# Gated cross-attention with rotary K/V, pipelined with hand-placed semaphores over 64 row tiles, followed by a dense eight-expert feed-forward pass

A Trainium2 kernel in raw Bass, reviewed for correctness before it was run.

## The reference

~~~python
import numpy as np
import jax
import jax.numpy as jnp
def _softmax(x, axis=-1):
    return jax.nn.softmax(x, axis=axis)
def _gelu(x):
    return jax.nn.gelu(x, approximate=True)
def _silu(x):
    return jax.nn.silu(x)
def _sigmoid(x):
    return jax.nn.sigmoid(x)
def _layernorm(x, axis=-1, eps=1e-05):
    m = jnp.mean(x, axis=axis, keepdims=True)
    v = jnp.var(x, axis=axis, keepdims=True)
    return (x - m) / jnp.sqrt(v + eps)
def _scatter_add(tgt, idx, src, axis=0):
    return tgt.at[idx].add(src)
def _segment_sum(src, seg, n):
    return jax.ops.segment_sum(src, seg, n)
kernel_name = 'mk_flamingo_gated_d1_seqx_r8_8a1ce5'
def setup_inputs(seed: int=0):
    np.random.seed(seed)
    _w = jnp.asarray
    def _rec_inputs():
        import jax
        import jax.numpy as jnp
        _rk = jax.random.key(seed)
        x = -0.0002928 + 1 * jax.random.normal(jax.random.fold_in(_rk, 1), (128, 64, 128), jnp.float32)
        _lenS = 64 - jax.random.randint(jax.random.fold_in(_rk, 7), (128,), 0, max(1, 64 // 4) + 1, jnp.int32)
        _lenS2 = 64 - jax.random.randint(jax.random.fold_in(_rk, 8), (128,), 0, max(1, 64 // 4) + 1, jnp.int32)
        _ctx_1024P = jax.random.normal(jax.random.fold_in(_rk, 11), (128, 16, 128), jnp.float32)
        _ctx_1024c = jax.random.dirichlet(jax.random.fold_in(_rk, 511), 0.3 * jnp.ones((16,), jnp.float32), (128, 64))
        _ctx_1024t = jnp.einsum('bsk,bkd->bsd', _ctx_1024c, _ctx_1024P)
        _ctx_1024t = _ctx_1024t * jax.lax.rsqrt(jnp.mean(jnp.square(_ctx_1024t)) + 1e-12) * 0.953939
        ctx_1024 = -1.39393e-06 + 0.999914 * (_ctx_1024t + 0.3 * jax.random.normal(jax.random.fold_in(_rk, 611), (128, 64, 128), jnp.float32))
        _g = jax.random.normal(jax.random.fold_in(_rk, 9001), (2, 1), jnp.float32)
        _g = jnp.sign(_g) * jnp.maximum(jnp.abs(_g), 1.0) + (_g == 0) * 1.0
        g_xattn = _g[0]
        g_ffn = _g[1]
        return (x, ctx_1024, g_xattn, g_ffn)
    x, ctx_1024, g_xattn, g_ffn = _rec_inputs()
    def _L0_xattn_setup():
        import jax, jax.numpy as jnp
        import numpy as np
        D_MODEL = 128
        N_HEADS = 16
        BATCH = 2
        SEQ = 256
        def _rope(x):
            d = x.shape[-1]
            half = d // 2
            seq = x.shape[-2]
            pos = jnp.arange(seq, dtype=jnp.float32)
            theta = 1.0 / 10000.0 ** (2.0 * jnp.arange(half, dtype=jnp.float32) / d)
            ang = pos[:, None] * theta[None, :]
            sin, cos = (jnp.sin(ang), jnp.cos(ang))
            x1 = x[..., 0::2]
            x2 = x[..., 1::2]
            r1 = x1 * cos - x2 * sin
            r2 = x1 * sin + x2 * cos
            return jnp.stack([r1, r2], axis=-1).reshape(x.shape)
        key = jax.random.key(seed)
        ks = jax.random.split(key, 8)
        s = 1.0 / np.sqrt(D_MODEL)
        return {'q': jax.random.normal(ks[0], (BATCH, SEQ, D_MODEL), jnp.float32), 'k': jax.random.normal(ks[1], (BATCH, SEQ, D_MODEL), jnp.float32), 'v': jax.random.normal(ks[2], (BATCH, SEQ, D_MODEL), jnp.float32), 'Wq': jax.random.normal(ks[3], (D_MODEL, D_MODEL), jnp.float32) * s, 'Wk': jax.random.normal(ks[4], (D_MODEL, D_MODEL), jnp.float32) * s, 'Wv': jax.random.normal(ks[5], (D_MODEL, D_MODEL), jnp.float32) * s, 'Wp': jax.random.normal(ks[6], (D_MODEL, D_MODEL), jnp.float32) * s, 'bp': jax.random.normal(ks[7], (D_MODEL,), jnp.float32) * s}
    _L0_xattn_all = _L0_xattn_setup()
    _L0_xattn_in = {k: v for k, v in _L0_xattn_all.items() if k in ('Wq', 'Wk', 'Wv', 'Wp', 'bp')}
    del _L0_xattn_all
    def _L0_ffn_setup():
        import jax, jax.numpy as jnp
        import numpy as np
        NUM_EXPERTS = 8
        TOP_K = 2
        key = jax.random.key(seed)
        ks = jax.random.split(key, 5)
        B, L, E, H, N = (2, 256, 128, 256, NUM_EXPERTS)
        return {'x': jax.random.normal(ks[0], (B, L, E), dtype=jnp.float32), 'gate_kernel': jax.random.normal(ks[1], (E, N), dtype=jnp.float32) / np.sqrt(E), 'w0_kernel': jax.random.normal(ks[2], (N, E, H), dtype=jnp.float32) / np.sqrt(E), 'w1_kernel': jax.random.normal(ks[3], (N, E, H), dtype=jnp.float32) / np.sqrt(E), 'wo_kernel': jax.random.normal(ks[4], (N, H, E), dtype=jnp.float32) / np.sqrt(H)}
    _L0_ffn_all = _L0_ffn_setup()
    _L0_ffn_in = {k: v for k, v in _L0_ffn_all.items() if k in ('gate_kernel', 'w0_kernel', 'w1_kernel', 'wo_kernel')}
    del _L0_ffn_all
    return {'x': x, 'ctx_1024': ctx_1024, 'g_xattn': g_xattn, 'g_ffn': g_ffn, 'L0_xattn_Wq': _L0_xattn_in['Wq'], 'L0_xattn_Wk': _L0_xattn_in['Wk'], 'L0_xattn_Wv': _L0_xattn_in['Wv'], 'L0_xattn_Wp': _L0_xattn_in['Wp'], 'L0_xattn_bp': _L0_xattn_in['bp'], 'L0_ffn_gate_kernel': _L0_ffn_in['gate_kernel'], 'L0_ffn_w0_kernel': _L0_ffn_in['w0_kernel'], 'L0_ffn_w1_kernel': _L0_ffn_in['w1_kernel'], 'L0_ffn_wo_kernel': _L0_ffn_in['wo_kernel']}
def reference(x, ctx_1024, g_xattn, g_ffn, L0_xattn_Wq, L0_xattn_Wk, L0_xattn_Wv, L0_xattn_Wp, L0_xattn_bp, L0_ffn_gate_kernel, L0_ffn_w0_kernel, L0_ffn_w1_kernel, L0_ffn_wo_kernel):
    import jax
    import jax.numpy as jnp
    def _L0_xattn_ref(q, k, v, Wq, Wk, Wv, Wp, bp):
        import jax, jax.numpy as jnp
        import numpy as np
        D_MODEL = 128
        N_HEADS = 16
        BATCH = 2
        SEQ = 256
        def _rope(x):
            d = x.shape[-1]
            half = d // 2
            seq = x.shape[-2]
            pos = jnp.arange(seq, dtype=jnp.float32)
            theta = 1.0 / 10000.0 ** (2.0 * jnp.arange(half, dtype=jnp.float32) / d)
            ang = pos[:, None] * theta[None, :]
            sin, cos = (jnp.sin(ang), jnp.cos(ang))
            x1 = x[..., 0::2]
            x2 = x[..., 1::2]
            r1 = x1 * cos - x2 * sin
            r2 = x1 * sin + x2 * cos
            return jnp.stack([r1, r2], axis=-1).reshape(x.shape)
        h = N_HEADS
        b, s, d = q.shape
        dh = d // h
        qp = q @ Wq.T
        kp = k @ Wk.T
        vp = v @ Wv.T
        kp = _rope(kp)
        vp = _rope(vp)
        qh = qp.reshape(b, s, h, dh).transpose(0, 2, 1, 3)
        kh = kp.reshape(b, s, h, dh).transpose(0, 2, 1, 3)
        vh = vp.reshape(b, s, h, dh).transpose(0, 2, 1, 3)
        scores = jnp.einsum('bhqd,bhkd->bhqk', qh, kh) / jnp.sqrt(jnp.float32(dh))
        weights = jax.nn.softmax(scores, axis=-1)
        ctx = jnp.einsum('bhqk,bhkd->bhqd', weights, vh)
        ctx = ctx.transpose(0, 2, 1, 3).reshape(b, s, d)
        return ctx @ Wp.T + bp
    def _L0_ffn_ref(x, gate_kernel, w0_kernel, w1_kernel, wo_kernel):
        import jax, jax.numpy as jnp
        import numpy as np
        NUM_EXPERTS = 8
        TOP_K = 2
        B, L, E = x.shape
        gate_logits = jnp.einsum('ble,en->bln', x, gate_kernel)
        top_k_weights, top_k_indices = jax.lax.top_k(gate_logits, TOP_K)
        softmax_probs = jax.nn.softmax(top_k_weights.astype(jnp.float32), axis=-1)
        weights = jnp.zeros_like(gate_logits)
        b_idx = jnp.arange(B)[:, None, None]
        l_idx = jnp.arange(L)[:, None]
        weights = weights.at[b_idx, l_idx, top_k_indices].set(softmax_probs)
        layer_w0 = jnp.einsum('ble,neh->blnh', x, w0_kernel)
        layer_w1 = jnp.einsum('ble,neh->blnh', x, w1_kernel)
        layer_mult = jax.nn.silu(layer_w0) * layer_w1
        intermediate = jnp.einsum('blnh,nhe->blne', layer_mult, wo_kernel)
        output = jnp.einsum('blne,bln->ble', intermediate, weights)
        return output
    x = x + jnp.tanh(g_xattn[0]) * _L0_xattn_ref(_layernorm(x, axis=-1), ctx_1024, ctx_1024, L0_xattn_Wq, L0_xattn_Wk, L0_xattn_Wv, L0_xattn_Wp, L0_xattn_bp)
    x = x + jnp.tanh(g_ffn[0]) * _L0_ffn_ref(_layernorm(x, axis=-1), L0_ffn_gate_kernel, L0_ffn_w0_kernel, L0_ffn_w1_kernel, L0_ffn_wo_kernel)
    return x
_drawn_inputs = setup_inputs
def setup_inputs(seed=0):
    import zlib
    import numpy as np
    out = dict(_drawn_inputs(seed))
    spreads = {}
    factors = {}
    for name, (base, spread) in spreads.items():
        noise = np.random.default_rng([zlib.crc32(name.encode()), seed]).standard_normal(out[name].shape)
        drawn = base * np.exp(spread * noise) if base else spread * noise
        out[name] = jnp.asarray(drawn.astype(out[name].dtype))
    for name, factor in factors.items():
        out[name] = (out[name] * factor).astype(out[name].dtype)
    return out
~~~

## The kernel

A first version; none has passed the check yet.

The kernel computes the whole Flamingo block in fp32 on one core, keeping the residual `xres` and the transposed second layernorm `zT` in SBUF for all 64 tiles of 128 rows. Attention runs as a software pipeline in which each engine walks the same step order. The steady part is a hardware loop of four steps, and its semaphore targets are computed from the tile number. Heads are separated by masking Q into `qblk` and placing K block-wise in `kfull`; a ones column in `v9` gives the softmax denominator from the same matmul as the numerator. A second block builds top-2 weights for all tiles, evaluates every expert and adds the weighted results into the residual.

~~~python
from contextlib import ExitStack
import concourse.bass as bass
from concourse import mybir
F32 = mybir.dt.float32
U32 = mybir.dt.uint32
ALU = mybir.AluOpType
ACT = mybir.ActivationFunctionType
AX_X = mybir.AxisListType.X
P = 128
NB, S, D = 128, 64, 128
H, DH = 16, 8
NT = NB * S // P
PAIRS = H // 2
E, HID = 8, 256
EPS = 1e-5
SCALE = float(DH) ** -0.5
VW = 2 * (DH + 1)
VPAD = 64
VROW = (PAIRS - 1) * VW + VPAD
OROW = 192
FIRST, LAST = -4, NT + 1
STEADY = 5
TURNS = (NT - 4 - STEADY) // 4
class Tile:
    def __init__(self, val, mod):
        self.val, self.mod = val, mod
    def buf(self, n):
        return self.mod % n
    def __add__(self, n):
        return Tile(self.val + n, self.mod + n)
def at_step(step, off):
    turn, u = step
    if turn is None:
        return Tile(u + off, u + off) if 0 <= u + off < NT else None
    return Tile(4 * turn + (STEADY + u + off), STEADY + u + off)
def pipeline(eng, body):
    for t in range(FIRST, STEADY):
        body((None, t))
    with eng.Fori(0, TURNS) as turn:
        for u in range(4):
            body((turn, u))
    for t in range(STEADY + 4 * TURNS, LAST + 1):
        body((None, t))
def wait_for(eng, sem, t, back=0, per=1, part=None):
    v = per * (t.val - back) + (per if part is None else part + 1)
    if isinstance(v, int) and v <= 0:
        return
    eng.wait_ge(sem, v)
def carry(eng):
    eng.nop(nofuse=True)
def flamingo_block(nc, A, out):
    with ExitStack() as ctx:
        def sb(name, shape, dt=F32):
            return ctx.enter_context(nc.sbuf_tensor(name, shape, dt))
        def ps(name):
            return ctx.enter_context(nc.psum_tensor(name, [P, 512], F32))
        def sem(name):
            return ctx.enter_context(nc.semaphore(name))
        xres = sb("xres", [P, NT, D])
        cring = sb("cring", [P, 4, D])
        zT = sb("zT", [P, NT, P])
        ident = sb("ident", [P, P])
        wnat = sb("wnat", [P, 4, D])
        wT = sb("wT", [P, 4, D])
        wperm = sb("wperm", [P, D])
        cosT = sb("cosT", [P, D])
        sinT = sb("sinT", [P, D])
        hmask = sb("hmask", [P, 4])
        gcol = sb("gcol", [P, 2])
        tg = sb("tg", [P, 2])
        bp = sb("bp", [P, D])
        bpg = sb("bpg", [P, D])
        mhalf = sb("mhalf", [P, 1])
        gatew = sb("gatew", [P, D])
        w0 = sb("w0", [P, E, HID])
        w1 = sb("w1", [P, E, HID])
        wo = sb("wo", [P, E, 2, D])
        st1, st2 = sb("st1", [P, 2, 6]), sb("st2", [P, 2, 6])
        mv1, mv2 = sb("mv1", [P, 2, 2]), sb("mv2", [P, 2, 2])
        ve1, ve2 = sb("ve1", [P, 2, 1]), sb("ve2", [P, 2, 1])
        rs1, rs2 = sb("rs1", [P, 2, 1]), sb("rs2", [P, 2, 1])
        xn = sb("xn", [P, 2, D])
        xcT = sb("xcT", [P, 2, 2 * D])
        ropA = sb("ropA", [P, 2, 2 * D])
        ropB = sb("ropB", [P, 2, 2 * D])
        kr = sb("kr", [P, 2, D])
        qblk = sb("qblk", [P, 2, 2, 4, S])
        kfull = sb("kfull", [P, 2, 4, D])
        v9 = sb("v9", [P, 4, 2, VROW])
        sx = sb("sx", [P, 2, 512])
        ex = sb("ex", [P, 2, 2, 512])
        mx = sb("mx", [P, 2, PAIRS])
        pT = sb("pT", [P, 2, 2, 512])
        rden = sb("rden", [S, 2, 2 * PAIRS])
        on = sb("on", [P, 2, D])
        oT = sb("oT", [P, 2, D])
        zn = sb("zn", [P, 2, D])
        zTs = sb("zTs", [P, 2, D])
        lg = sb("lg", [P, NT, E])
        psS = [ps("psS0"), ps("psS1")]
        psP = [ps("psP0"), ps("psP1")]
        psX = ps("psX")
        psK = ps("psK")
        psO = ps("psO")
        psG = ps("psG")
        weights_in, experts_in, tiles_in = sem("weights_in"), sem("experts_in"), sem("tiles_in")
        ident_ready, zero_ready, ones_ready = sem("ident_ready"), sem("zero_ready"), sem("ones_ready")
        wp_ready = sem("wp_ready")
        wT_ps, wT_sb, tanh_ready, bias_ready, half_ready = sem("wT_ps"), sem("wT_sb"), sem("tanh_ready"), sem("bias_ready"), sem("half_ready")
        st1_done, mv1_done, ve1_done, rs1_done = sem("st1_done"), sem("mv1_done"), sem("ve1_done"), sem("rs1_done")
        xn_done, xb_done, xc_ps, xc_sb = sem("xn_done"), sem("xb_done"), sem("xc_ps"), sem("xc_sb")
        q_ps, kv_ps, q_sb, rope_done = sem("q_ps"), sem("kv_ps"), sem("q_sb"), sem("rope_done")
        kr_done, v9_done, kT_ps, kT_sb = sem("kr_done"), sem("v9_done"), sem("kT_ps"), sem("kT_sb")
        s_ps, mx_done, sub_done, exp_done = sem("s_ps"), sem("mx_done"), sem("sub_done"), sem("exp_done")
        p_ps, p_sb, pv_ps, rden_done, on_done = sem("p_ps"), sem("p_sb"), sem("pv_ps"), sem("rden_done"), sem("on_done")
        oT_ps, oT_sb, attn_ps, x1_done = sem("oT_ps"), sem("oT_sb"), sem("attn_ps"), sem("x1_done")
        st2_done, mv2_done, ve2_done, rs2_done = sem("st2_done"), sem("mv2_done"), sem("ve2_done"), sem("rs2_done")
        zn_done, z_ps, z_sb, lg_ps, lg_sb = sem("zn_done"), sem("z_ps"), sem("z_sb"), sem("lg_ps"), sem("lg_sb")
        x_d = A["x"].rearrange("b s d -> (b s) d").rearrange("(t p) d -> p t d", p=P)
        c_d = A["ctx_1024"].rearrange("b s d -> (b s) d").rearrange("(t p) d -> p t d", p=P)
        o_d = out.rearrange("b s d -> (b s) d").rearrange("(t p) d -> p t d", p=P)
        def one(ap, t):
            return ap[:, t.val, :] if isinstance(t.val, int) else ap[:, bass.ds(t.val, 1), :].squeeze(1)
        with nc.Block() as block:
            @block.sync
            def _(sp):
                for n, w in enumerate(("L0_xattn_Wq", "L0_xattn_Wk", "L0_xattn_Wv", "L0_xattn_Wp")):
                    sp.dma_start(wnat[:, n, :], A[w]).then_inc(weights_in, 16)
                sp.dma_start(cosT[:, :], A["rope_cos"]).then_inc(weights_in, 16)
                sp.dma_start(sinT[:, :], A["rope_sin"]).then_inc(weights_in, 16)
                sp.dma_start(hmask[:, :], A["head_mask"]).then_inc(weights_in, 16)
                sp.dma_start(gcol[:, 0:1], A["g_xattn"].unsqueeze(0).broadcast_to([P, 1])).then_inc(weights_in, 16)
                sp.dma_start(gcol[:, 1:2], A["g_ffn"].unsqueeze(0).broadcast_to([P, 1])).then_inc(weights_in, 16)
                sp.dma_start(bp[:, :], A["L0_xattn_bp"].unsqueeze(0).broadcast_to([P, D])).then_inc(weights_in, 16)
                sp.wait_ge(zero_ready, 4)
                sp.dma_start(gatew[:, 0:E], A["L0_ffn_gate_kernel"]).then_inc(weights_in, 16)
                def load(t):
                    wait_for(sp, tiles_in, t, back=1, per=32)
                    carry(sp)
                    wait_for(sp, xc_ps, t, back=4)
                    carry(sp)
                    sp.dma_start(one(xres, t), one(x_d, t)).then_inc(tiles_in, 16)
                    sp.dma_start(cring[:, t.buf(4), :], one(c_d, t)).then_inc(tiles_in, 16)
                for t in range(4):
                    load(Tile(t, t))
                with sp.Fori(1, NT // 4) as turn:
                    for u in range(4):
                        load(Tile(4 * turn + u, u))
                sp.dma_start(w0[:, :, :], A["L0_ffn_w0_kernel"].rearrange("e d h -> d e h")).then_inc(experts_in, 16)
                sp.dma_start(w1[:, :, :], A["L0_ffn_w1_kernel"].rearrange("e d h -> d e h")).then_inc(experts_in, 16)
                for e in range(E):
                    sp.dma_start(wo[:, e, :, :], A["L0_ffn_wo_kernel"][e].rearrange("(k h) d -> h k d", k=2)).then_inc(experts_in, 16)
            @block.tensor
            def _(pe):
                pe.wait_ge(weights_in, 16 * 11)
                pe.wait_ge(ident_ready, 2)
                pe.wait_ge(wp_ready, 2)
                for n in range(4):
                    last = pe.transpose(psS[0][:, n * D:(n + 1) * D], wnat[:, n, :] if n < 3 else wperm[:, :], ident[:, :])
                last.then_inc(wT_ps, 1)
                pe.wait_ge(wT_sb, 2)
                pe.wait_ge(ones_ready, 1)
                def step(s):
                    if t := at_step(s, 1):
                        wait_for(pe, kT_sb, t)
                        wait_for(pe, q_sb, t)
                        for b in range(2):
                            wait_for(pe, sub_done, t, back=1, per=2, part=b)
                            for jp in range(2):
                                last = pe.matmul(psS[b][:, jp * 256:(jp + 1) * 256],
                                                 qblk[:, t.buf(2), b, 2 * jp:2 * jp + 2, :].rearrange("p j q -> p (j q)"),
                                                 kfull[:, t.buf(2), :, b * S:(b + 1) * S], start=True, stop=True)
                            last.then_inc(s_ps, 1)
                    if t := at_step(s, -1):
                        wait_for(pe, oT_sb, t)
                        wait_for(pe, lg_sb, t, back=1)
                        pe.matmul(psG[:, 0:D], oT[:, t.buf(2), :], wT[:, 3, :], start=True, stop=True).then_inc(attn_ps, 1)
                    if t := at_step(s, 0):
                        for b in range(2):
                            wait_for(pe, exp_done, t, per=2, part=b)
                            wait_for(pe, p_sb, t, back=1, per=2, part=b)
                            for n in range(4):
                                last = pe.transpose(psP[b][:, n * P:(n + 1) * P],
                                                    ex[:, t.buf(2), b, n * P:(n + 1) * P], ident[:, :])
                            last.then_inc(p_ps, 1)
                    if t := at_step(s, 2):
                        wait_for(pe, kr_done, t)
                        pe.transpose(psK[:, 256:384], kr[:, t.buf(2), :], ident[:, :]).then_inc(kT_ps, 1)
                    if t := at_step(s, 3):
                        wait_for(pe, xn_done, t)
                        wait_for(pe, tiles_in, t, per=32)
                        wait_for(pe, q_sb, t, back=1)
                        pe.transpose(psX[:, 0:P], xn[:, t.buf(2), :], ident[:, :])
                        pe.transpose(psX[:, P:2 * P], cring[:, t.buf(4), :], ident[:, :]).then_inc(xc_ps, 1)
                    if t := at_step(s, 0):
                        wait_for(pe, v9_done, t, per=4)
                        wait_for(pe, oT_sb, t, back=1)
                        for b in range(2):
                            wait_for(pe, p_sb, t, per=2, part=b)
                            for n in range(PAIRS):
                                g, jp, hp = n // 4, n // 2 % 2, n % 2
                                o = (2 * jp + g) * P + hp * S
                                last = pe.matmul(psO[0:S, b * OROW + n * VW:b * OROW + n * VW + VPAD],
                                                 pT[:, t.buf(2), b, o:o + S],
                                                 v9[:, t.buf(4), b, n * VW:n * VW + VPAD], start=True, stop=True)
                        last.then_inc(pv_ps, 1)
                    if t := at_step(s, 3):
                        wait_for(pe, xc_sb, t)
                        pe.matmul(psX[:, 2 * P:3 * P], wT[:, 0, :], xcT[:, t.buf(2), 0:P], start=True, stop=True).then_inc(q_ps, 1)
                        wait_for(pe, kT_sb, t, back=1)
                        pe.matmul(psK[:, 0:2 * D], xcT[:, t.buf(2), P:2 * P], wT[:, 1:3, :], start=True, stop=True).then_inc(kv_ps, 1)
                    if t := at_step(s, -1):
                        wait_for(pe, zn_done, t)
                        pe.transpose(psG[:, P:2 * P], zn[:, t.buf(2), :], ident[:, :]).then_inc(z_ps, 1)
                    if t := at_step(s, 0):
                        wait_for(pe, on_done, t, per=2)
                        pe.transpose(psO[:, 384:512], on[:, t.buf(2), :], ident[:, :]).then_inc(oT_ps, 1)
                    if t := at_step(s, -1):
                        wait_for(pe, z_sb, t, per=2)
                        pe.matmul(psG[:, 256:384], zTs[:, t.buf(2), :], gatew[:, :], start=True, stop=True).then_inc(lg_ps, 1)
                pipeline(pe, step)
            @block.scalar
            def _(act):
                act.wait_ge(weights_in, 16 * 11)
                nc.scalar.activation(tg[:, :], gcol[:, :], ACT.Tanh).then_inc(tanh_ready, 1)
                act.wait_ge(wT_ps, 1)
                nc.scalar.copy(wT[:, 0:3, :], psS[0][:, 0:3 * D].rearrange("p (a b) -> p a b", a=3)).then_inc(wT_sb, 1)
                act.wait_ge(tanh_ready, 1)
                nc.scalar.activation(wT[:, 3, :], psS[0][:, 3 * D:4 * D], ACT.Copy, scale=tg[:, 0:1]).then_inc(wT_sb, 1)
                act.wait_ge(zero_ready, 4)
                def step(s):
                    if t := at_step(s, -1):
                        wait_for(act, oT_ps, t)
                        wait_for(act, attn_ps, t, back=2)
                        nc.scalar.copy(oT[:, t.buf(2), :], psO[:, 384:512]).then_inc(oT_sb, 1)
                    if t := at_step(s, 0):
                        for b in range(2):
                            wait_for(act, p_ps, t, per=2, part=b)
                            wait_for(act, pv_ps, t, back=2)
                            nc.scalar.copy(pT[:, t.buf(2), b, :], psP[b][:, :]).then_inc(p_sb, 1)
                    if t := at_step(s, 2):
                        wait_for(act, kT_ps, t)
                        wait_for(act, s_ps, t, back=2, per=2)
                        for g in range(4):
                            r = slice(32 * g, 32 * g + 32)
                            last = nc.scalar.copy(kfull[r, t.buf(2), g, :], psK[r, 256:384])
                        last.then_inc(kT_sb, 1)
                    if t := at_step(s, 3):
                        wait_for(act, xc_ps, t)
                        wait_for(act, kv_ps, t, back=2)
                        nc.scalar.copy(xcT[:, t.buf(2), :], psX[:, 0:2 * P]).then_inc(xc_sb, 1)
                    if t := at_step(s, 1):
                        for b in range(2):
                            wait_for(act, sub_done, t, per=2, part=b)
                            wait_for(act, p_ps, t, back=2, per=2)
                            nc.scalar.activation(ex[:, t.buf(2), b, :], sx[:, b, :], ACT.Exp, scale=SCALE).then_inc(exp_done, 1)
                    if t := at_step(s, -1):
                        wait_for(act, z_ps, t)
                        wait_for(act, lg_ps, t, back=2)
                        nc.scalar.copy(zTs[:, t.buf(2), :], psG[:, P:2 * P]).then_inc(z_sb, 1)
                        nc.scalar.copy(one(zT, t), psG[:, P:2 * P]).then_inc(z_sb, 1)
                pipeline(act, step)
            @block.vector
            def _(dve):
                nc.vector.memset(kfull[:, :, :, :], 0.0).then_inc(zero_ready, 1)
                nc.vector.memset(v9[:, :, :, :], 0.0).then_inc(zero_ready, 1)
                nc.vector.memset(gatew[:, :], 0.0).then_inc(zero_ready, 1)
                nc.vector.memset(mhalf[:, :], -0.5).then_inc(zero_ready, 1)
                dve.wait_ge(zero_ready, 4)
                ones = v9[:, :, :, 0:PAIRS * VW].rearrange("p u b (n w) -> p (u b) n w", w=VW)
                nc.vector.memset(ones[0:S, :, :, DH], 1.0)
                nc.vector.memset(ones[S:P, :, :, VW - 1], 1.0).then_inc(ones_ready, 1)
                dve.wait_ge(weights_in, 16 * 11)
                for g in range(2):
                    nc.vector.tensor_copy(wperm[:, g * 64:(g + 1) * 64].rearrange("p (r c w) -> p r c w", r=4, c=2),
                                          wnat[:, 3, g * 64:(g + 1) * 64].rearrange("p (c r w) -> p r c w", r=4, c=2)).then_inc(wp_ready, 1)
                dve.wait_ge(tanh_ready, 1)
                nc.vector.tensor_scalar(bpg[:, :], bp[:, :], tg[:, 0:1], None, ALU.mult).then_inc(bias_ready, 1)
                def step(s):
                    if t := at_step(s, -2):
                        wait_for(dve, lg_ps, t)
                        nc.vector.tensor_copy(one(lg, t), psG[:, 256:256 + E]).then_inc(lg_sb, 1)
                    if t := at_step(s, 2):
                        wait_for(dve, kv_ps, t)
                        wait_for(dve, kr_done, t, back=2)
                        wait_for(dve, v9_done, t, back=2, per=4)
                        kv = psK[:, 0:2 * D].rearrange("p (a f) -> p a f", a=2)
                        cs = cosT[:, :].unsqueeze(1).broadcast_to([P, 2, D])
                        nc.vector.tensor_tensor(ropA[:, t.buf(2), :].rearrange("p (a f) -> p a f", a=2), kv, cs, ALU.mult)
                        swapped = psK[:, 0:2 * D].rearrange("p (a f o) -> p a f o", a=2, o=2)[:, :, :, ::-1]
                        sn = sinT[:, :].rearrange("p (f o) -> p f o", o=2).unsqueeze(1).broadcast_to([P, 2, D // 2, 2])
                        nc.vector.tensor_tensor(ropB[:, t.buf(2), :].rearrange("p (a f o) -> p a f o", a=2, o=2),
                                                swapped, sn, ALU.mult).then_inc(rope_done, 1)
                        wait_for(dve, q_ps, t)
                        wait_for(dve, s_ps, t, back=2, per=2)
                        nc.vector.tensor_tensor(qblk[:, t.buf(2), :, :, :],
                                                psX[:, 2 * P:3 * P].rearrange("p (b q) -> p b q", b=2).unsqueeze(2).broadcast_to([P, 2, 4, S]),
                                                hmask[:, :].unsqueeze(1).unsqueeze(3).broadcast_to([P, 2, 4, S]),
                                                ALU.mult).then_inc(q_sb, 1)
                    if t := at_step(s, 4):
                        wait_for(dve, tiles_in, t, per=32)
                        wait_for(dve, mv1_done, t, back=2)
                        carry(dve)
                        nc.vector.bn_stats(st1[:, t.buf(2), :], one(xres, t)).then_inc(st1_done, 1)
                        wait_for(dve, st1_done, t)
                        wait_for(dve, ve1_done, t, back=2)
                        carry(dve)
                        nc.vector.bn_aggr(mv1[:, t.buf(2), :], st1[:, t.buf(2), :]).then_inc(mv1_done, 1)
                    def softmax_in(b):
                        if t := at_step(s, 1):
                            sc = psS[b][:, :].rearrange("p (n k) -> p n k", k=S)
                            wait_for(dve, s_ps, t, per=2, part=b)
                            nc.vector.tensor_reduce(mx[:, b, :], sc, AX_X, ALU.max).then_inc(mx_done, 1)
                            wait_for(dve, mx_done, t, per=2, part=b)
                            wait_for(dve, exp_done, t, back=1, per=2, part=b)
                            nc.vector.tensor_tensor(sx[:, b, :].rearrange("p (n k) -> p n k", k=S), sc,
                                                    mx[:, b, :].unsqueeze(2).broadcast_to([P, PAIRS, S]),
                                                    ALU.subtract).then_inc(sub_done, 1)
                    softmax_in(0)
                    if t := at_step(s, -1):
                        wait_for(dve, attn_ps, t)
                        wait_for(dve, xb_done, t)
                        nc.vector.tensor_tensor(one(xres, t), psG[:, 0:D], one(xres, t), ALU.add).then_inc(x1_done, 1)
                        wait_for(dve, x1_done, t)
                        carry(dve)
                        nc.vector.bn_stats(st2[:, t.buf(2), :], one(xres, t)).then_inc(st2_done, 1)
                        wait_for(dve, st2_done, t)
                        carry(dve)
                        nc.vector.bn_aggr(mv2[:, t.buf(2), :], st2[:, t.buf(2), :]).then_inc(mv2_done, 1)
                    softmax_in(1)
                    if t := at_step(s, 4):
                        wait_for(dve, rs1_done, t)
                        wait_for(dve, xc_ps, t, back=2)
                        nc.vector.tensor_scalar(xn[:, t.buf(2), :], one(xres, t), mv1[:, t.buf(2), 0:1],
                                                rs1[:, t.buf(2), :], ALU.subtract, ALU.mult).then_inc(xn_done, 1)
                    if t := at_step(s, -1):
                        wait_for(dve, rs2_done, t)
                        wait_for(dve, z_ps, t, back=2)
                        nc.vector.tensor_scalar(zn[:, t.buf(2), :], one(xres, t), mv2[:, t.buf(2), 0:1],
                                                rs2[:, t.buf(2), :], ALU.subtract, ALU.mult).then_inc(zn_done, 1)
                    if t := at_step(s, 0):
                        wait_for(dve, pv_ps, t)
                        wait_for(dve, oT_ps, t, back=2)
                        o = psO[0:S, 0:2 * OROW].rearrange("p (b c) -> p b c", b=2)[:, :, 0:PAIRS * VW] \
                            .rearrange("p b (h w) -> p b h w", w=DH + 1)
                        nc.vector.reciprocal(rden[:, :, :], o[:, :, :, DH]).then_inc(rden_done, 1)
                        wait_for(dve, rden_done, t)
                        for b in range(2):
                            nc.vector.tensor_tensor(on[b * S:(b + 1) * S, t.buf(2), :].rearrange("p (h w) -> p h w", w=DH),
                                                    o[:, b, :, 0:DH],
                                                    rden[:, b, :].unsqueeze(2).broadcast_to([S, H, DH]),
                                                    ALU.mult).then_inc(on_done, 1)
                pipeline(dve, step)
            @block.gpsimd
            def _(pool):
                nc.gpsimd.memset(ident[:, :], 0.0).then_inc(ident_ready, 1)
                pool.wait_ge(ident_ready, 1)
                nc.gpsimd.affine_select(out=ident[:, :], in_=ident[:, :], compare_op=ALU.not_equal, fill=1.0, base=0,
                                        pattern=[[-1, P]], channel_multiplier=1).then_inc(ident_ready, 1)
                pool.wait_ge(zero_ready, 4)
                pool.wait_ge(ones_ready, 1)
                pool.wait_ge(bias_ready, 1)
                def rstd(t, mv, ve, rs, mv_done, ve_done, rs_done, used, per):
                    wait_for(pool, mv_done, t)
                    carry(pool)
                    nc.gpsimd.tensor_scalar(ve[:, t.buf(2), :], mv[:, t.buf(2), 1:2], EPS, None, ALU.add).then_inc(ve_done, 1)
                    wait_for(pool, ve_done, t)
                    wait_for(pool, used, t, back=2, per=per)
                    nc.gpsimd.tensor_tensor(rs[:, t.buf(2), :], ve[:, t.buf(2), :], mhalf[:, :], ALU.pow).then_inc(rs_done, 1)
                def step(s):
                    if t := at_step(s, 2):
                        wait_for(pool, rope_done, t)
                        wait_for(pool, kT_ps, t, back=2)
                        nc.gpsimd.tensor_tensor(kr[:, t.buf(2), :], ropA[:, t.buf(2), 0:D], ropB[:, t.buf(2), 0:D],
                                                ALU.add).then_inc(kr_done, 1)
                    if t := at_step(s, 4):
                        rstd(t, mv1, ve1, rs1, mv1_done, ve1_done, rs1_done, xn_done, 1)
                        wait_for(pool, rs1_done, t)
                    if t := at_step(s, 2):
                        wait_for(pool, pv_ps, t, back=4)
                        for n, (b, c) in enumerate(((0, 0), (0, 1), (1, 0), (1, 1))):
                            src = [r[b * S:(b + 1) * S, t.buf(2), D:2 * D]
                                   .rearrange("p (g c r w) -> p g c r w", g=2, c=2, w=DH)[:, :, c, :, :] for r in (ropA, ropB)]
                            dst = v9[c * S:(c + 1) * S, t.buf(4), b, 0:PAIRS * VW] \
                                .rearrange("p (g r c w) -> p g r c w", g=2, c=2, w=DH + 1)[:, :, :, c, 0:DH]
                            if n >= 1:
                                wait_for(pool, v9_done, t, per=4, part=n - 1)
                            nc.gpsimd.tensor_tensor(dst, src[0], src[1], ALU.add).then_inc(v9_done, 1)
                        wait_for(pool, v9_done, t, per=4)
                    if t := at_step(s, -1):
                        rstd(t, mv2, ve2, rs2, mv2_done, ve2_done, rs2_done, zn_done, 1)
                    if t := at_step(s, 3):
                        wait_for(pool, xn_done, t)
                        nc.gpsimd.tensor_tensor(one(xres, t), one(xres, t), bpg[:, :], ALU.add).then_inc(xb_done, 1)
                pipeline(pool, step)
        feed_forward_dense(nc, ctx, sb, sem, xres, zT, lg, tg, w0, w1, wo, psS + psP, psO, psG, experts_in, o_d)
def feed_forward_dense(nc, ctx, sb, sem, xres, zT, lg, tg, w0, w1, wo, banks, psY0, psY1, experts_in, o_d):
    top, idx = sb("top", [P, NT, 8]), sb("idx", [P, NT, 8], U32)
    idf = sb("idf", [P, NT, 2])
    iot = sb("iot", [P, E])
    pr = sb("pr", [P, NT, 3])
    oh = sb("oh", [P, NT, E])
    wgt = sb("wgt", [P, NT, E])
    hs = sb("hs", [P, 2, 256])
    hT = sb("hT", [P, 2, 2, P])
    gate_step, exp2_done, iota_done = sem("gate_step"), sem("exp2_done"), sem("iota_done")
    h_ps, silu_done, h_sb, y_ps, y_done, out_done = sem("h_ps"), sem("silu_done"), sem("h_sb"), sem("y_ps"), sem("y_done"), sem("out_done")
    psY = [psY0, psY1]
    with nc.Block() as block:
        @block.gpsimd
        def _(pool):
            nc.gpsimd.iota(iot[:, :], pattern=[[1, E]], base=0, channel_multiplier=0,
                           allow_small_or_imprecise_dtypes=True).then_inc(iota_done, 1)
        @block.scalar
        def _(act):
            act.wait_ge(gate_step, 4)
            nc.scalar.activation(pr[:, :, 0], pr[:, :, 2], ACT.Exp).then_inc(exp2_done, 1)
            with act.Fori(0, NT) as t:
                for e in range(E):
                    act.wait_ge(h_ps, E * t + e + 1)
                    if e >= 2:
                        act.wait_ge(h_sb, E * t + e - 1)
                    nc.scalar.activation(hs[:, e % 2, :], banks[e % 4][:, 0:256], ACT.Silu).then_inc(silu_done, 1)
        @block.tensor
        def _(pe):
            pe.wait_ge(experts_in, 16 * (2 + E))
            pe.wait_ge(gate_step, 8)
            with pe.Fori(0, NT) as t:
                z = zT[:, bass.ds(t, 1), :].squeeze(1)
                def up(e):
                    if e >= 4:
                        pe.wait_ge(h_sb, E * t + e - 3)
                    for w, o in ((w0, 0), (w1, 256)):
                        for k in range(2):
                            last = pe.matmul(banks[e % 4][:, o + k * P:o + (k + 1) * P], w[:, e, k * P:(k + 1) * P], z, start=True, stop=True)
                    last.then_inc(h_ps, 1)
                def down(e):
                    pe.wait_ge(h_sb, E * t + e + 1)
                    if e >= 2:
                        pe.wait_ge(y_done, E * t + e - 1)
                    for k in range(2):
                        last = pe.matmul(psY[e % 2][:, 0:D], hT[:, e % 2, k, :], wo[:, e, k, :], start=(k == 0), stop=(k == 1))
                    last.then_inc(y_ps, 1)
                up(0)
                for e in range(1, E):
                    up(e)
                    down(e - 1)
                down(E - 1)
                pe.wait_ge(y_done, E * t + E)
        @block.vector
        def _(dve):
            for t in range(NT):
                nc.vector.max(top[:, t, :], lg[:, t, :])
            last = nc.vector.memset(wgt[:, :, :], 0.0)
            last.then_inc(gate_step, 1)
            dve.wait_ge(gate_step, 1)
            for t in range(NT):
                last = nc.vector.max_index(idx[:, t, :], top[:, t, :], lg[:, t, :])
            last.then_inc(gate_step, 1)
            dve.wait_ge(gate_step, 2)
            nc.vector.tensor_copy(idf[:, :, :], idx[:, :, 0:2]).then_inc(gate_step, 1)
            nc.vector.tensor_tensor(pr[:, :, 2], top[:, :, 1], top[:, :, 0], ALU.subtract).then_inc(gate_step, 1)
            dve.wait_ge(exp2_done, 1)
            nc.vector.tensor_scalar(pr[:, :, 2], pr[:, :, 0], 1.0, None, ALU.add).then_inc(gate_step, 1)
            dve.wait_ge(gate_step, 5)
            nc.vector.reciprocal(pr[:, :, 1], pr[:, :, 2]).then_inc(gate_step, 1)
            dve.wait_ge(gate_step, 6)
            nc.vector.tensor_scalar(pr[:, :, 1], pr[:, :, 1], tg[:, 1:2], None, ALU.mult).then_inc(gate_step, 1)
            dve.wait_ge(gate_step, 7)
            nc.vector.tensor_tensor(pr[:, :, 0], pr[:, :, 1], pr[:, :, 0], ALU.mult).then_inc(gate_step, 1)
            dve.wait_ge(gate_step, 8)
            dve.wait_ge(iota_done, 1)
            n = 8
            for j, c in ((0, 1), (1, 0)):
                nc.vector.tensor_tensor(oh[:, :, :], iot[:, :].unsqueeze(1).broadcast_to([P, NT, E]),
                                        idf[:, :, j:j + 1].broadcast_to([P, NT, E]), ALU.is_equal).then_inc(gate_step, 1)
                n += 1
                dve.wait_ge(gate_step, n)
                nc.vector.tensor_tensor(oh[:, :, :], oh[:, :, :], pr[:, :, c:c + 1].broadcast_to([P, NT, E]), ALU.mult).then_inc(gate_step, 1)
                n += 1
                dve.wait_ge(gate_step, n)
                nc.vector.tensor_tensor(wgt[:, :, :], wgt[:, :, :], oh[:, :, :], ALU.add).then_inc(gate_step, 1)
                n += 1
                dve.wait_ge(gate_step, n)
            with dve.Fori(0, NT) as t:
                x1 = xres[:, bass.ds(t, 1), :].squeeze(1)
                wt = wgt[:, bass.ds(t, 1), :].squeeze(1)
                def mult(e):
                    dve.wait_ge(silu_done, E * t + e + 1)
                    if e >= 2:
                        dve.wait_ge(y_ps, E * t + e - 1)
                    nc.vector.tensor_tensor(hT[:, e % 2, :, :], banks[e % 4][:, 256:512].rearrange("p (k c) -> p k c", k=2),
                                            hs[:, e % 2, :].rearrange("p (k c) -> p k c", k=2), ALU.mult).then_inc(h_sb, 1)
                def add(e):
                    dve.wait_ge(y_ps, E * t + e + 1)
                    if e:
                        dve.wait_ge(y_done, E * t + e)
                    nc.vector.scalar_tensor_tensor(out=x1, in0=psY[e % 2][:, 0:D], scalar=wt[:, e:e + 1], in1=x1,
                                                   op0=ALU.mult, op1=ALU.add).then_inc(y_done, 1)
                mult(0)
                for e in range(1, E):
                    mult(e)
                    add(e - 1)
                add(E - 1)
        @block.sync
        def _(sp):
            with sp.Fori(0, NT) as t:
                sp.wait_ge(y_done, E * t + E)
                carry(sp)
                sp.dma_start(o_d[:, bass.ds(t, 1), :].squeeze(1), xres[:, bass.ds(t, 1), :].squeeze(1)).then_inc(out_done, 16)
            sp.wait_ge(out_done, 16 * NT)
_INS = ["x", "ctx_1024", "g_xattn", "g_ffn", "L0_xattn_Wq", "L0_xattn_Wk", "L0_xattn_Wv", "L0_xattn_Wp", "L0_xattn_bp",
        "L0_ffn_gate_kernel", "L0_ffn_w0_kernel", "L0_ffn_w1_kernel", "L0_ffn_wo_kernel"]
def shape_constants():
    import numpy as np
    theta = (np.float32(1.0) / np.float32(10000.0) ** (np.float32(2.0) * np.arange(D // 2, dtype=np.float32) / np.float32(D))).astype(np.float32)
    ang = np.arange(S, dtype=np.float32)[:, None] * theta[None, :]
    cos, sin = np.cos(ang), np.sin(ang)
    cos2 = np.repeat(cos, 2, axis=1)
    sin2 = np.stack([-sin, sin], axis=-1).reshape(S, D)
    mask = (np.arange(D)[:, None] // DH % 4 == np.arange(4)[None, :])
    return {"rope_cos": np.tile(cos2, (P // S, 1)).astype(np.float32), "rope_sin": np.tile(sin2, (P // S, 1)).astype(np.float32),
            "head_mask": mask.astype(np.float32)}
def kernel(**inputs):
    import numpy as _np
    import concourse.bacc as _bacc
    from concourse import mybir as _mybir
    from concourse.bass_utils import run_bass_kernel_spmd as _run
    nc = _bacc.Bacc("TRN2", target_bir_lowering=False, num_devices=1)
    arrays, args = {}, {}
    for name, a in [(n, inputs[n]) for n in _INS] + list(shape_constants().items()):
        a = _np.ascontiguousarray(a)
        arrays[f"in_{name}_dram"] = a
        args[name] = nc.dram_tensor(f"in_{name}_dram", a.shape, _mybir.dt.from_np(a.dtype), kind="ExternalInput").ap()
    out = nc.dram_tensor("out_0_dram", (NB, S, D), F32, kind="ExternalOutput").ap()
    flamingo_block(nc, args, out)
    r = _run(nc, [arrays], core_ids=[0])
    return r.results[0]["out_0_dram"]
~~~

## The check

The check is the build for the chip, then a run in the instruction-level simulator with its race detector on. The run must end, and the outputs must be finite and agree with the reference within bounds. The ways it can end:

A. it passes
B. a data race: two accesses to the same memory (SBUF, PSUM or DRAM) that nothing orders, a PSUM bank conflict among them
C. a semaphore race: a wait that different increments can meet, or an increment or clear that is not ordered with a wait and can change what the wait sees
D. deadlock or hang: instructions wait on each other for ever, whether the build finds the cycle, the simulator stops, or the run times out
E. NaN or inf turns up in an output or on the way
F. wrong values: finite, but they differ from the reference by more than the check allows
G. a read of memory that was never written or still holds another tile's data, or an access out of bounds
H. the build refuses the kernel: no space, an operand or instruction that the hardware rules do not allow, or a check of the builder such as low-precision accumulation
I. the chip stops the program with an error

## The review, before the run

**Loop bounds.** `TURNS` is 13, so the prologue runs steps -4..4, the loop 5..56 and the epilogue 57..65. Tiles inside the loop lie between 3 and 60. `mod` differs from `val` by a multiple of four, so `buf(2)` and `buf(4)` agree with the real tile. No `Tile` is falsy.

**PSUM banks.** All eight are used, and ordering must hold per bank.
- `psX`: the transposes of t wait `q_sb` t-1, and the Q matmul waits `xc_sb` t. Safe.
- `psK`: the K transpose waits `kr_done`, which follows both rope reads. The next K/V matmul waits `kT_sb` t-1. Safe.
- `psO`: PV waits `oT_sb` t-1. The transpose into columns 384:512 waits both `on_done` increments. Safe.
- `psG`: attention waits `lg_sb` t-1, the z transpose waits `zn_done`, and the logits wait both `z_sb` increments. Safe.
- `psS` and `psP` wait `sub_done` and `p_sb` of t-1 for the same `b`. Safe.

PV writes 64 columns every 18, so neighbours overlap. Each is a complete `start=True` group, and the Trainium skill's TensorE page says matmuls complete in program order. The last window ends at 192+190=382, below 384.

**SBUF reuse.**
- `xn`, `xcT`, `kr`, `qblk`, `kfull`, `ex`, `pT`, `on`, `oT`, `zn` and `zTs` each wait on the consumer of t-2.
- `v9` and `cring` wait on t-4. `sx` waits on `exp_done` t-1.
- `ropA` and `ropB` wait on both `kr_done` and `v9_done` of t-2.
- `mv2`, `st2` and `ve2` have no direct wait. `st2`, `ve2` and Pool's read of `mv2` are ordered through `rs2_done` t-2, which the vector engine waits on before `zn`; the read of `mv2` by `zn` t-2 is ordered through `zn_done`, which PE waits on before the logits matmul whose `lg_ps` the vector engine waits on.
- `rden` and `mx` are single, and are ordered through `pv_ps` and `s_ps` of the next tile.
- `xres`: the Pool bias add waits `xn_done`, the residual add waits `xb_done`, and the statistics wait `x1_done`.

**Semaphore counts.** `weights_in` reaches 11×16=176 and only the total is awaited. A new pair of loads is issued only at `tiles_in` ≥ 32t, so 32(t+1) can mean only that both loads of tile t have landed. `experts_in` is 160 and `out_done` 1024, totals again. Every compute semaphore has one incrementing engine.

**Deadlock.** Within step s, every PE wait is met by step s-1 or by an earlier part of step s on ACT, DVE or Pool. An example is `kr_done` s+2, which needs `rope_done` s+2, which needs `kv_ps` s+2 from PE step s-1. SP needs `xc_ps` t-4, three steps behind DVE's demand. The `gatew` load waits only on memsets.

**Feed-forward.** `up(e)` waits `h_sb` 8t+e-3, `down(e)` waits `y_done` 8t+e-1, and PE closes each tile on `y_done` 8t+8. `hs` and `hT` are guarded by `h_sb` and `y_ps`. `gate_step` runs 1..14 from DVE alone. PE's wait for 8 also covers ACT, through `exp2_done`.

**Layout and values.** PV slot n=4g+r, half c holds head 8g+4c+r in `v9`. `wperm` applies the same order to the projection. The rotary sign table gives -sin on even and +sin on odd positions. Top-2 weights are 1/(1+e) and e/(1+e), matched to indices 0 and 1.

**Uninitialised reads.** `kfull`, `v9` and `gatew` are cleared before partial writes. The last `v9` slice ends at 190=`VROW`.

**Hardware rules.** No vector instruction takes two PSUM inputs, a case the Trainium skill's PSUM page warns about. `qblk` and `ropB` use exactly three free dimensions, matching the three 3-D patterns in the skill's DVE operand page. SBUF comes to roughly 150 KiB per partition.

**Least trusted.** The operand forms the build must accept: `scalar=wt[:, e:e+1]`, a loop-indexed pointer scalar beside loop-indexed `x1`; the reversed read `[:, :, :, ::-1]`; and `ALU.pow` on Pool. No ordering fault was found.

Chances: A 0.54, B 0.11, C 0.04, D 0.05, E 0.02, F 0.06, G 0.02, H 0.14, I 0.02.

Forecast: A

## The result

The version passed the check.

## Why

The version passed, so the build took every instruction and the race detector found nothing to report in the run. Which line carries which part is read from the code. No earlier try and no run with a part left out is shown, so every slip named below is not run.

**PSUM banks.** Each bank is handed between engines with a wait at every change of owner.
- `psG` takes the attention product, the transposed `zn` and the logits in turn. PE waits `wait_for(pe, lg_sb, t, back=1)`, then `wait_for(pe, zn_done, t)`, then `wait_for(pe, z_sb, t, per=2)`.
- ACT increments `z_sb` twice per tile, once for `zTs` and once for `zT`. Counting one per tile would have let the logits matmul write `psG` while ACT still read it for `zT`.
- In `psO`, the transpose into columns 384:512 waits `wait_for(pe, on_done, t, per=2)`. Waiting for one half would have let it meet the DVE read of the other.
- `psK` is refilled only after `wait_for(pe, kT_sb, t, back=1)`, when all four `kfull` copies have read it.

**Overlapping PV windows.** Each matmul writes 64 columns, and the next starts 18 further on. The excess that reaches a later slot's columns is overwritten there, since all use `start=True` and run in order of `n`. The last window of the second half ends at 192+190=382, short of the transpose at 384. Issuing `n` in descending order would have left wrong products in slots 1 to 7.

**Step order.** Each wait of PE in step s is met by step s-1, or by work in step s that needs no later PE instruction; the exception is `tiles_in`, which SP raises and whose load of tile t needs only `xc_ps` of t-4 from PE. For example, `attn_ps` for s-1 needs `lg_sb` for s-2. DVE produces that first in step s, from `lg_ps`, which PE issued at the end of step s-1.

**Loop values.** The prologue ends at step 4, 13 turns of four cover 5 to 56, and the epilogue starts at 57. Inside the loop `mod` stands for `val` less `4 * turn`, so two-deep and four-deep slots come out the same. A turn of three steps would have broken both.

**Shared load counter.** Both loads of a tile raise `tiles_in`. SP waits for 32t before it issues tile t, so a consumer's 32(t+1) cannot be met by a later tile's increments.

**Head order.** Slot 4g+r, half c, holds head 8g+4c+r. The `wperm` copy swaps r and c in the columns of Wp in the same way, so the projection sees matching rows. Transposing the plain Wp from `wnat` in place of `wperm` would have given finite, wrong values.

**Feed-forward.** PE ends each tile with `pe.wait_ge(y_done, E * t + E)`. That covers the banks, `hs` and `hT` at the tile boundary, where the guards `e >= 2` and `e >= 4` do not apply.

**Not settled.** The outcome gives no margin on the error bound. Nothing shown explains why `carry` is needed. In the second block, `nc.vector.max(top[:, t, :], lg[:, t, :])` has no wait of its own for the last `lg` copy. It rests on the block boundary.

## On a chip

A simulator pass leaves open the chip's own rounding in `ACT.Exp`, `ACT.Silu`, `ACT.Tanh` and `ALU.pow`, which (`ACT.Silu` apart, since it comes after the gate) could also change a near-tied top-2 choice, and whether the same-engine read of `lg` after the block boundary is as well ordered there. The places are read from the code; nothing shown ran on a chip.

## The review in hindsight

The forecast was right. The deciding step was the pass over the banks, "ordering must hold per bank", joined to the step-order argument under Deadlock. Together they cover two of the ways for such a pipeline to fail, a PSUM conflict and a deadlock.

The three operand forms it trusted least, the loop-indexed pointer scalar, the reversed read and `ALU.pow` on Pool, were accepted. Until the outcome they were the right place for the 0.14 on H, since no printed line closes them.

There are two small flaws. "SBUF comes to roughly 150 KiB" is low: adding the declared shapes gives about 159 KiB, which still fits. The review also treats the blocks separately and never says what orders the last `lg` copy before the reads by `nc.vector.max`. That crossing has no wait in the code and should have been listed as resting on the block boundary.

## What to carry to other kernels

In a hand-synchronised pipeline, list the owners of each PSUM bank in turn and find the wait at every hand-over, counting all increments per tile, not just one. Check that every wait in a step is met by the previous step or by earlier work in the same step, including the shortened first and last steps. Where two blocks share buffers, name what orders the crossing.
